# A change to a kernel

A Trainium2 kernel in raw Bass. Each change is traced through the code before it is run; then its result is given, and at the end why.

## The inputs

From the reference program:

~~~python
kernel_name = 'mk_decoder_postln_d1_seqx_r4_81aeb2'
~~~

The reference program's inputs, by name, type and shape:

~~~text
x: float32 [8, 112, 256]
ctx_1024: float32 [8, 375, 256]
mask_1x1xSxS2_ik0: int32 [1, 1, 112, 375]
L0_attn_w_qkv: float32 [256, 3072]
L0_attn_w_out: float32 [1024, 256]
L0_attn_b_out: float32 [256]
L0_xattn_Wq: float32 [256, 256]
L0_xattn_bq: float32 [256]
L0_xattn_Wk: float32 [256, 256]
L0_xattn_bk: float32 [256]
L0_xattn_Wv: float32 [256, 256]
L0_xattn_bv: float32 [256]
L0_xattn_Wo: float32 [256, 256]
L0_xattn_bo: float32 [256]
L0_ffn_up: float32 [8, 512, 256]
L0_ffn_gate: float32 [8, 512, 256]
L0_ffn_down: float32 [8, 256, 512]
L0_ffn_router: float32 [8, 256]
L0_ffn_w_up_s: float32 [512, 256]
L0_ffn_w_gate_s: float32 [512, 256]
L0_ffn_w_down_s: float32 [256, 512]
~~~

## The kernel

This version passes the check below. Parts that the changes do not touch are left out, as marked.

~~~python
from contextlib import ExitStack
import concourse.bass as bass
from concourse import mybir
dt = mybir.dt
F32, F32R, BF16, I32, U32 = dt.float32, dt.float32r, dt.bfloat16, dt.int32, dt.uint32
ALU = mybir.AluOpType
ACT = mybir.ActivationFunctionType
AX = mybir.AxisListType
B, S, C = 8, 112, 256
KC = C // 128
H = 16
D1 = 64
INNER = H * D1
G1 = 4
S2 = 375
KT = 3
SK = S2 // KT
D2 = C // H
VP = 32
E, HID = 8, 512
HT = HID // 128
T = B * S
TILE = 128
ROUTED_TILES = (T - E) // TILE + E
EPS = 1e-5
MASKED = 1e30
S2P = S2 + 1
PAIRS_H = H // 2
PARTS_K, PARTS_Q = (0, 1, 0, 1), (0, 0, 1, 1)
STACK_DMAS = len(PARTS_K) * 2
LAG = 3
PT_RING = 8
PAIRS = B // 2
def build(nc, a, out):
    ctx = ExitStack()
    with ctx:
        def sb(name, shape, d=F32):
            return ctx.enter_context(nc.sbuf_tensor(name, shape, d))
        def sem(name):
            return ctx.enter_context(nc.semaphore(name))
        def sems(name, n):
            return [sem(f"{name}_{j}") for j in range(n)]
        bank = [ctx.enter_context(nc.psum_tensor(f"bank{j}", [128, 512], F32)) for j in range(8)]
        slots_x = nc.dram_tensor("slots_x", (ROUTED_TILES * TILE, C), F32, kind="Internal").ap()
        slots_y = nc.dram_tensor("slots_y", (ROUTED_TILES * TILE, C), F32, kind="Internal").ap()
        k_parts = nc.dram_tensor("k_parts", (2, 2, C, S2P), F32, kind="Internal").ap()
        q_parts = nc.dram_tensor("q_parts", (2, 2, C, S), F32, kind="Internal").ap()
        ident = sb("ident", [128, 128])
        minus_half = sb("minus_half", [S, 1])
        xres = sb("xres", [S, B, C])
        x2T = sb("x2T", [128, KC, T])
        wx = sb("wx", [128, 4, KC, C])
        cols = sb("cols", [128, 2, KC])
# ... lines 54 to 61 left out
        dns = sb("dns", [128, HT, C])
        zeros = sb("zeros", [128, C])
        UG, DN = KC * 2 * HID, HT * C
        ARENA = E * (UG + DN)
        with ExitStack() as upper:
            upper.enter_context(nc.sbuf_tensor("lower_half", [128, ARENA // 2], F32))
            kst = upper.enter_context(nc.sbuf_tensor("kst", [128, 2, PAIRS_H, S2P], F32R))
            qst = upper.enter_context(nc.sbuf_tensor("qst", [128, 2, PAIRS_H, S], F32R))
            p2_more = upper.enter_context(nc.sbuf_tensor("p2_more", [S, 4, S2], F32))
            pT2 = upper.enter_context(nc.sbuf_tensor("pT2", [128, PT_RING, KT, S], F32))
        arena = sb("arena", [128, ARENA])
        top = [0]
        def carve(n):
            top[0] += n
            assert top[0] <= ARENA // 2 or top[0] - n >= ARENA // 2 and top[0] <= ARENA
            return arena[:, top[0] - n:top[0]]
        wout = carve(INNER // 128 * C).rearrange("p (k n) -> p k n", n=C)
        v1 = [carve(INNER)[0:S] for _ in range(2)]
# ... lines 80 to 109 left out
        on2T = sb("on2T", [128, KC, S])
        mask_i = sb("mask_i", [S, S2], I32)
        mask0 = sb("mask0", [S, S2])
        allm = sb("allm", [S, 1])
# ... lines 114 to 121 left out
        ones = sb("ones", [S, 128])
        logit = sb("logit", [S, B, E])
        top8 = sb("top8", [S, B, 8])
        tidx = sb("tidx", [S, B, 8], U32)
        choice = sb("choice", [S, B])
        onehot = sb("onehot", [S, B, E])
        incl = sb("incl", [S, B, E])
        cnt = sb("cnt", [128, B + 1, E])
        fills = sb("fills", [128, E, 7])
        ntile = sb("ntile", [128, E])
        ends = sb("ends", [128, E + 1])
        pos = sb("pos", [S, B, E])
        slotf = sb("slotf", [S, B])
        slot = sb("slot", [S, B], U32)
        steps7 = sb("steps7", [128, 7])
        eidx = sb("eidx", [128, E])
        tiles_i = sb("tiles_i", [1, ROUTED_TILES])
        past = sb("past", [1, ROUTED_TILES, E - 1])
        expertf = sb("expertf", [1, ROUTED_TILES])
        expert = sb("expert", [1, ROUTED_TILES], I32)
        xs = sb("xs", [128, 2, C])
        xsT = sb("xsT", [128, 2, KC, 128])
        hr = mid[:, 0, 0:2 * HID].rearrange("p (b n) -> p b n", b=2)
        hrT = sb("hrT", [128, 2, HT, 128])
        gr = p2_all[:, 2 * C:2 * C + HID]
        yr = p2_all[:, 0:2 * C].rearrange("p (b n) -> p b n", b=2)
        ysh = v2_all[0:S, 0:B * C].rearrange("p (b n) -> p b n", b=B)
        ygat = xres
        mv3 = sb("mv3", [S, B, 2])
        st3 = sb("st3", [S, B, 6])
        ve3 = sb("ve3", [S, B])
        rs3 = sb("rs3", [S, B])
        pause = sem("pause")
        consts = sem("consts")
        w_loaded = {n: sem(f"w_{n}") for n in ("v", "q", "k", "out", "x", "small", "mask", "shared")}
        w_experts = sem("w_experts")
        xT_loaded = sems("xT_loaded", 2)
        zeroed = sem("zeroed")
        proj1 = sems("proj1", 6)
        evac1 = sems("evac1", 6)
        scores1 = sems("scores1", 4)
# ... lines 163 to 194 left out
        x2t_pe, x2t_sb = sem("x2t_pe"), sem("x2t_sb")
        s_logit, s_route, s_incl, s_eload = sem("s_logit"), sem("s_route"), sem("s_incl"), sem("s_eload")
        sh_gu, sh_g, sh_h, sh_y, sh_ysb = (sem(n) for n in ("sh_gu", "sh_g", "sh_h", "sh_y", "sh_ysb"))
        scattered, gathered = sem("scattered"), sem("gathered")
        xs_loaded, ys_stored = sems("xs_loaded", 2), sems("ys_stored", 2)
        xst_pe, xst_sb, gu_pe, g_sb, h_sb, ht_pe, ht_sb, yr_pe, yr_sb = (
            sem(n) for n in ("xst_pe", "xst_sb", "gu_pe", "g_sb", "h_sb", "ht_pe", "ht_sb", "yr_pe", "yr_sb"))
        fin, ve3s, rstd3, done3, stored = sem("fin"), sem("ve3s"), sem("rstd3"), sem("done3"), sem("stored")
        PE_S1, PE_J1, PE_T1, PE_U1, PE_W1 = bank[0:2], bank[2:4], bank[4], bank[5:7], bank[7]
        PE_S2, PE_T2, PE_V2, PE_M2, PE_J2 = bank[0:3], bank[3:5], bank[5], bank[6], bank[7]
        def head1(g, n):
            return 2 * G1 * (g // 2) + 2 * n + g % 2
        def heads_done(b, h):
            return b * (H // 4) + (h // 4 + 1)
        def over_batches(eng, step):
            for p in range(2):
                step(p, p, 0, p == 0, False)
            with eng.Fori(1, PAIRS - 1) as i:
                for p in range(2):
                    step(i * 2 + p, p, i, False, False)
            for p in range(2):
                step(B - 2 + p, p, PAIRS - 1, False, p == 1)
        def late(b):
            return isinstance(b, int) and b >= B - 2
        def wait_ring(eng, h, b, first):
            if h >= PT_RING:
                eng.wait_ge(pv2, 4 * b + (h - PT_RING) // 4 + 1)
            elif not first:
                eng.wait_ge(pv2, 4 * b + (h + H - PT_RING) // 4 + 1 - 4)
        ROUTE_ONEHOT, ROUTE_SLOTS, ROUTE_EXPERTS = 4, 21, 24
        block = ctx.enter_context(nc.Block())
        @block.sync
        def _(sp):
            for p in range(2):
                sp.dma_start(xT[p], a["xT"][p]).then_inc(xT_loaded[p], 16)
            for n, part in (("v", 2), ("q", 0), ("k", 1)):
                cut = slice(part * INNER, (part + 1) * INNER)
                sp.dma_start(wqkv[:, :, cut], a["wqkv"][:, :, cut]).then_inc(w_loaded[n], 16)
            sp.dma_start(wout, a["wout"]).then_inc(w_loaded["out"], 16)
            sp.dma_start(xres[:], a["x"]).then_inc(w_loaded["x"], 16)
            for j, n in enumerate(("b_out", "bv", "bo")):
                sp.dma_start(rows[:, j, :], a[n].to_broadcast([128, C])).then_inc(w_loaded["small"], 16)
            sp.dma_start(mask_i[:], a["mask"]).then_inc(w_loaded["mask"], 16)
            sp.dma_start(cols[:, 0, :], a["bq"]).then_inc(w_loaded["small"], 16)
            sp.dma_start(cols[:, 1, :], a["bk"]).then_inc(w_loaded["small"], 16)
            sp.dma_start(routerT[:], a["router"]).then_inc(w_loaded["small"], 16)
            for j, n in enumerate(("wq", "wk", "wv", "wo")):
                sp.dma_start(wx[:, j], a[n]).then_inc(w_loaded["small"], 16)
            for p in range(2):
                sp.dma_start(ctxT[:, p], a["ctxT"][p]).then_inc(ctx_loaded[p], 16)
            sp.dma_start(ugs[:], a["ug"][E]).then_inc(w_loaded["shared"], 16)
            sp.dma_start(dns[:], a["dn"][E]).then_inc(w_loaded["shared"], 16)
            def load_xT(b, p, i):
                sp.wait_ge(proj1[5], b - 1)
                sp.dma_start(xT[p], a["xT"][b]).then_inc(xT_loaded[p], 16)
            with sp.Fori(1, PAIRS) as i:
                for p in range(2):
                    load_xT(i * 2 + p, p, i)
            sp.wait_ge(consts, 3)
            for t in range(ROUTED_TILES):
                sp.dma_start(slots_x[t * TILE:(t + 1) * TILE, :], zeros[:]).then_inc(zeroed, 16)
            def stack(b, p, early):
                sp.wait_ge(q_lo, b + 1)
                sp.dma_start(q_parts[p].rearrange("c (m x) n -> x c m n", x=128), q_hl[:].bitcast(F32)).then_inc(q_stored, 16)
                sp.wait_ge(k_lo, b * KC + KC)
                sp.dma_start(k_parts[p].rearrange("c (m x) n -> x c m n", x=128), k_hl[:].bitcast(F32)).then_inc(k_stored, 16)
                if not early:
                    sp.wait_ge(scores2[3], heads_done(b - 2, H - 1))
                    sp.sem_inc(pause, 1)
                for parts, parts_stored, held, dst, loaded in ((PARTS_Q, q_stored, q_parts, qst, qst_loaded),
                                                               (PARTS_K, k_stored, k_parts, kst, kst_loaded)):
                    sp.wait_ge(parts_stored, (b + 1) * 16)
                    by_head = held[p].rearrange("c (h a r) n -> c a r h n", a=2, r=D2)
                    for copy in range(4):
                        for odd in range(2):
                            to = 64 * odd + D2 * copy
                            sp.dma_start(dst[to:to + D2, p].bitcast(F32), by_head[parts[copy], odd]).then_inc(loaded[p], 16)
            def load_ctx(b, p):
                sp.wait_ge(v_pe, (b - 2) * KT + KT)
                sp.dma_start(ctxT[:, p], a["ctxT"][b]).then_inc(ctx_loaded[p], 16)
            def stage2(b, p, i, first, last):
                if not late(b):
                    load_ctx(b + 2, p)
                    stack(b + 2, p, False)
                if p == 0:
                    sp.dma_start(ug[:, bass.ds(i, 1)], a["ug"][bass.ds(i, 1)].rearrange("e p k n -> p e k n")).then_inc(w_experts, 16)
                else:
                    sp.dma_start(dn[:, bass.ds(i, 1)], a["dn"][bass.ds(i, 1)].rearrange("e p k n -> p e k n")).then_inc(w_experts, 16)
            sp.wait_ge(proj1[5], B)
            for p in range(2):
                stack(p, p, True)
            sp.wait_ge(wout1, B)
            over_batches(sp, stage2)
            sp.wait_ge(pv2, 4 * B)
            for e in range(E // 2, E):
                sp.dma_start(ug[:, e], a["ug"][e]).then_inc(w_experts, 16)
                sp.dma_start(dn[:, e], a["dn"][e]).then_inc(w_experts, 16)
            def load_tile(t, p, first):
                if not first:
                    sp.wait_ge(xst_pe, t - 1)
                sp.dma_start(xs[:, p], slots_x[bass.ds(t * TILE, TILE), :]).then_inc(xs_loaded[p], 16)
            def store_tile(t, p):
                sp.wait_ge(yr_sb, t + 1)
                sp.dma_start(slots_y[bass.ds(t * TILE, TILE), :], yr[:, p]).then_inc(ys_stored[p], 16)
            sp.wait_ge(scattered, 16 * B)
            for p in range(2):
                load_tile(p, p, True)
            with sp.Fori(0, ROUTED_TILES // 2 - 1) as i:
                for p in range(2):
                    load_tile(i * 2 + 2 + p, p, False)
                    store_tile(i * 2 + p, p)
            for p in range(2):
                store_tile(ROUTED_TILES - 2 + p, p)
            for b in range(B):
                sp.wait_ge(done3, b + 1)
                sp.dma_start(out[b], ygat[:, b]).then_inc(stored, 16)
            sp.wait_ge(stored, 16 * B)
        @block.gpsimd
        def _(g):
            g.memset(ident[:], 0.0).then_inc(consts, 1)
            g.memset(minus_half[:], -0.5).then_inc(consts, 1)
            g.memset(zeros[:], 0.0).then_inc(consts, 1)
            g.wait_ge(consts, 3)
            g.affine_select(out=ident[:], in_=ident[:], compare_op=ALU.not_equal, fill=1.0, base=0,
                            pattern=[[-1, 128]], channel_multiplier=1).then_inc(consts, 1)
            g.wait_ge(consts, 4)
            g.memset(k_hl[:, :, :, S2:S2P].bitcast(F32), 0.0).then_inc(consts, 1)
            g.wait_ge(consts, 5)
            g.memset(ones[:], 1.0).then_inc(consts, 1)
            g.memset(v2_all[:], 0.0).then_inc(v2_ones, 1)
            g.wait_ge(v2_ones, 1)
            g.memset(v2[:, :, :, :, D2:D2 + 1], 1.0).then_inc(v2_ones, 1)
            g.wait_ge(consts, 6)
            g.affine_select(out=upto[:], in_=ones[:, 0:S], compare_op=ALU.is_ge, fill=0.0, base=0,
                            pattern=[[1, S]], channel_multiplier=-1).then_inc(consts, 1)
            g.iota(steps7[:], pattern=[[TILE, 7]], base=0, channel_multiplier=0,
                   allow_small_or_imprecise_dtypes=True).then_inc(consts, 1)
            g.iota(eidx[:], pattern=[[1, E]], base=0, channel_multiplier=0,
                   allow_small_or_imprecise_dtypes=True).then_inc(consts, 1)
            g.iota(tiles_i[:], pattern=[[1, ROUTED_TILES]], base=0, channel_multiplier=0,
                   allow_small_or_imprecise_dtypes=True).then_inc(consts, 1)
            g.wait_ge(w_loaded["x"], 16)
            g.wait_ge(w_loaded["small"], 16 * 10)
            def copy_x1(b, p, first):
                g.wait_ge(x1_done, b + 1)
                if not first:
                    g.wait_ge(x1t_pe, b - 1)
                    g.wait_ge(xb2, b - 1)
                g.sem_inc(pause, 1)
                g.tensor_copy(x1c[:, p], xres[:, b]).then_inc(x1c_done, 1)
            def split_q(b, first):
                g.wait_ge(q_sb, b + 1)
                if not first:
                    g.wait_ge(q_stored, b * 16)
                g.sem_inc(pause, 1)
                g.tensor_copy(q_hl[:, 0], qf[:]).then_inc(q_hi, 1)
                g.wait_ge(q_hi, b + 1)
                g.tensor_tensor(q_hl[:, 1], qf[:], q_hl[:, 0].bitcast(F32), ALU.subtract).then_inc(q_lo, 1)
            def stage1(b, p, i, first, last):
                if not (isinstance(b, int) and b < 2):
                    g.wait_ge(y1, b - 1)
                g.tensor_tensor(xb[:, p], xres[:, b], rows[0:S, 0], ALU.add).then_inc(xb1, 1)
                if last:
                    copy_x1(0, 0, True)
                    split_q(0, True)
                g.wait_ge(ve1, b + 1)
                g.tensor_tensor(rstd[:, p:p + 1], veps[:, p:p + 1], minus_half[:], ALU.pow).then_inc(rstd1, 1)
            over_batches(g, stage1)
            def stage2(b, p, i, first, last):
                g.wait_ge(x1c_done, b + 1)
                if not (isinstance(b, int) and b < 2):
                    g.wait_ge(y2, b - 1)
                g.tensor_tensor(xb[:, p], x1c[:, p], rows[0:S, 2], ALU.add).then_inc(xb2, 1)
                if not late(b):
                    copy_x1(b + 2, p, False)
                    split_q(b + 2, False)
                if not first:
                    tail(b - 1, 1 - p)
            def tail(b, p):
                g.wait_ge(ve2, b + 1)
                g.tensor_tensor(rstd[:, p:p + 1], veps[:, p:p + 1], minus_half[:], ALU.pow).then_inc(rstd2, 1)
                g.wait_ge(x2_done, b + 1)
                g.sem_inc(pause, 1)
                g.tensor_copy(xres[:, b], x2c[:, p]).then_inc(x2_kept, 1)
            copy_x1(1, 1, True)
            split_q(1, False)
            over_batches(g, stage2)
            tail(B - 1, 1)
            g.wait_ge(s_route, ROUTE_SLOTS)
            g.wait_ge(zeroed, 16 * ROUTED_TILES)
            g.wait_ge(x2_kept, B)
            for b in range(B):
                g.indirect_dma_start(slots_x, bass.IndirectOffsetOnAxis(slot[:, b:b + 1], 0), xres[:, b], None).then_inc(scattered, 16)
            for p in range(2):
                g.wait_ge(ys_stored[p], 16 * (ROUTED_TILES // 2))
            for b in range(B):
                g.indirect_dma_start(ygat[:, b], None, slots_y, bass.IndirectOffsetOnAxis(slot[:, b:b + 1], 0)).then_inc(gathered, 16)
            for b in range(B):
                g.wait_ge(ve3s, b + 1)
                g.tensor_tensor(rs3[:, b:b + 1], ve3[:, b:b + 1], minus_half[:], ALU.pow).then_inc(rstd3, 1)
        @block.tensor
        def _(pe):
            pe.wait_ge(consts, 4)
            def project1(c, b, p, i, first):
                if c == 0:
                    pe.wait_ge(xT_loaded[p], (i + 1) * 16)
                if first and c in (0, 2, 4):
                    pe.wait_ge(w_loaded["vqk"[c // 2]], 16)
                if c >= 2:
                    pe.wait_ge(evac1[c - 2], b + 1)
                elif not first:
                    pe.wait_ge(evac1[c + 4], b)
                J = PE_J1[c % 2]
                if c < 2:
                    for k in range(KC):
# ... lines 410 to 431 left out
            def turn(g, b, first):
                pe.wait_ge(norm1[g], b + 1)
                if g >= 1:
                    pe.wait_ge(pt1[g - 1], b + 1)
                elif not first:
                    pe.wait_ge(pt1[3], b)
                for n in range(G1):
                    mm = pe.transpose(PE_T1[0:S, n * S:(n + 1) * S], p1[g][:, n, :], ident[0:S, 0:S])
                mm.then_inc(turn1[g], 1)
            def value1(g, b, p, first):
                pe.wait_ge(pt1[g], b + 1)
                if g == 0:
                    pe.wait_ge(evac1[1], b + 1)
                if g % 2 == 0 and not first:
                    pe.wait_ge(ot1[g // 2], b)
                for n in range(G1):
                    h = head1(g, n)
                    col = (h // 2 % 4) * S
                    mm = pe.matmul(PE_U1[g // 2][64 * (h % 2):64 * (h % 2) + 64, col:col + S],
                                   v1[p][:, h * D1:(h + 1) * D1], pT1[g % 2][:, n, :], start=True, stop=True)
                mm.then_inc(pv1[g], 1)
# ... lines 453 to 464 left out
            M = PE_M2
            def turn_x1(b, p, M=PE_M2):
                pe.wait_ge(x1c_done, b + 1)
                for k in range(KC):
                    mm = pe.transpose(M[:, k * S:(k + 1) * S], x1c[:, p, k * 128:(k + 1) * 128], ident[0:S, 0:S])
                mm.then_inc(x1t_pe, 1)
            def project_q(b, p, M=PE_M2):
                pe.wait_ge(x1t_sb, b + 1)
                for m in range(KC):
                    for k in range(KC):
                        mm = pe.matmul(M[:, m * S:(m + 1) * S], wx[:, 0, k, m * 128:(m + 1) * 128], x1T[:, k, :],
                                       start=(k == 0), stop=(k == KC - 1))
                mm.then_inc(q_pe, 1)
# ... lines 478 to 489 left out
            def project_v(t, b, p, J=PE_J2):
                if J is PE_J2:
                    if t == 0:
                        pe.wait_ge(k_lo, b * KC + KC)
                    else:
                        pe.wait_ge(v_sb, b * KT + t)
                for k in range(KC):
                    mm = pe.matmul(J[0:SK, 0:C], ctxT[:, p, k, t * SK:(t + 1) * SK], wx[:, 2, k, :],
                                   start=(k == 0), stop=(k == KC - 1))
                mm.then_inc(v_pe, 1)
# ... lines 500 to 557 left out
            def turn2_(h, b, first):
                pe.wait_ge(exp2[h % 4], heads_done(b, h))
                if h >= 2:
                    pe.wait_ge(pt2[(h - 2) % 4], heads_done(b, h - 2))
                elif not first:
                    pe.wait_ge(pt2[(H - 2 + h) % 4], heads_done(b - 1, H - 2 + h))
                else:
                    pe.wait_ge(k_lo, 2 * KC)
                for t in range(KT):
                    mm = pe.transpose(PE_T2[h % 2][0:SK, t * S:(t + 1) * S], p2[h % 8][:, t * SK:(t + 1) * SK], ident[0:S, 0:S])
                mm.then_inc(turn2[h % 4], 1)
# ... lines 569 to 581 left out
            def turn_o(b):
                pe.wait_ge(ot2, b + 1)
                for n in range(4):
                    mm = pe.transpose(M[0:S, n * 128:(n + 1) * 128], oT2[:, n, :], ident[:])
                mm.then_inc(on_pe, 1)
            def turn_on(b):
                pe.wait_ge(on_sb, b + 1)
                for k in range(KC):
                    mm = pe.transpose(M[:, k * S:(k + 1) * S], o2[:, k * 128:(k + 1) * 128], ident[0:S, 0:S])
                mm.then_inc(ont_pe, 1)
            def out2(b):
                pe.wait_ge(ont_sb, b + 1)
                for k in range(KC):
                    mm = pe.matmul(M[0:S, 0:C], on2T[:, k, :], wx[:, 3, k, :], start=(k == 0), stop=(k == KC - 1))
                mm.then_inc(wo_pe, 1)
            def turn_x2(b, p):
                pe.wait_ge(x2_done, b + 1)
                for k in range(KC):
                    mm = pe.transpose(M[:, k * S:(k + 1) * S], x2c[:, p, k * 128:(k + 1) * 128], ident[0:S, 0:S])
                mm.then_inc(x2t_pe, 1)
# ... lines 602 to 609 left out
                def turn_x1_next():
                    if isinstance(b, int) and b < 2:
                        pe.wait_ge(q_sb, b + 2)
                    else:
                        pe.wait_ge(x2t_sb, b - 1)
                    turn_x1(b + 2, p)
                def turn_o_prev():
                    if late(b):
                        pe.wait_ge(x2t_sb, b - 1)
                    else:
                        pe.wait_ge(q_sb, b + 3)
                    turn_o(b - 1)
# ... lines 622 to 660 left out
            for grp in range(2):
                for m in range(HT):
# ... lines 663 to 665 left out
                        for k in range(KC):
                            mm = pe.matmul(bank[2 + 2 * (n_gu % 2) + part][:, 0:4 * S],
                                           ugs[:, k, part * HID + m * 128:part * HID + (m + 1) * 128],
                                           x2T[:, k, grp * 4 * S:(grp + 1) * 4 * S], start=(k == 0), stop=(k == KC - 1))
                    mm.then_inc(sh_gu, 1)
                    n_gu += 1
                    if n_gu == 1:
                        pe.wait_ge(s_route, ROUTE_ONEHOT)
                        pe.matmul(bank[1][0:S, 0:B * E], upto[:], onehot[:].rearrange("p b e -> p (b e)"), start=True, stop=True)
                        pe.matmul(bank[1][:, B * E:2 * B * E], ones[:], onehot[:].rearrange("p b e -> p (b e)"),
                                  start=True, stop=True).then_inc(s_incl, 1)
                pe.wait_ge(sh_h, n_gu)
                for n in range(4):
                    b = grp * 4 + n
                    if b >= 2:
                        pe.wait_ge(sh_ysb, b - 1)
                    for m in range(HT):
                        mm = pe.matmul(bank[6 + b % 2][0:S, 0:C], hTs[:, m, n * S:(n + 1) * S], dns[:, m, :],
                                       start=(m == 0), stop=(m == HT - 1))
                    mm.then_inc(sh_y, 1)
            pe.wait_ge(s_route, ROUTE_EXPERTS)
            pe.wait_ge(w_experts, 32 * E)
            pe.wait_ge(sh_ysb, B)
            XB, GB, UB, HB, YB = bank[0], bank[2:4], bank[4:6], bank[1], bank[6]
            def head_tile(t, p, i, first):
                pe.wait_ge(xs_loaded[p], (i + 1) * 16)
                if not first:
                    pe.wait_ge(xst_sb, t)
                for k in range(KC):
                    mm = pe.transpose(XB[:, k * 128:(k + 1) * 128], xs[:, p, k * 128:(k + 1) * 128], ident[:])
                mm.then_inc(xst_pe, 1)
            def gate_up(t, p, e, early):
                pe.wait_ge(xst_sb, t + 1)
                if not early:
                    pe.wait_ge(h_sb, t - 1)
                for part, bk in ((0, GB[p]), (1, UB[p])):
                    for k in range(KC):
                        mm = pe.matmul(bk[:, :], xsT[:, p, k, :], ug[:, e, k, part * HID:(part + 1) * HID],
                                       start=(k == 0), stop=(k == KC - 1))
                mm.then_inc(gu_pe, 1)
            def turn_h(t, p, first):
                pe.wait_ge(h_sb, t + 1)
                if not first:
                    pe.wait_ge(ht_sb, t)
                for m in range(HT):
                    mm = pe.transpose(HB[:, m * 128:(m + 1) * 128], hr[:, p, m * 128:(m + 1) * 128], ident[:])
                mm.then_inc(ht_pe, 1)
            def down(t, p, e, first):
                pe.wait_ge(ht_sb, t + 1)
                if not first:
                    pe.wait_ge(yr_sb, t)
                for m in range(HT):
                    mm = pe.matmul(YB[:, 0:C], hrT[:, p, m, :], dn[:, e, m, :], start=(m == 0), stop=(m == HT - 1))
                mm.then_inc(yr_pe, 1)
            def expert_of(t):
                return pe.value_load(expert[0:1, bass.ds(t, 1)], min_val=0, max_val=E - 1)
            last = ROUTED_TILES - 1
            head_tile(0, 0, 0, True)
            e = expert_of(0)
            gate_up(0, 0, e, True)
            head_tile(1, 1, 0, False)
            gate_up(1, 1, expert_of(1), True)
            turn_h(0, 0, True)
            head_tile(2, 0, 1, False)
            down(0, 0, expert_of(0), True)
            def step(t, p, i):
                gate_up(t + 1, 1 - p, expert_of(t + 1), False)
                turn_h(t, p, False)
                head_tile(t + 2, p, i + 1, False)
                down(t, p, expert_of(t), False)
            with pe.Fori(0, (ROUTED_TILES - 4) // 2) as i:
                step(i * 2 + 1, 1, i)
                step(i * 2 + 2, 0, i + 1)
            t = last - 2
            step(t, t % 2, t // 2)
            gate_up(last, 1, expert_of(last), False)
            turn_h(last - 1, 0, False)
            down(last - 1, 0, expert_of(last - 1), False)
            turn_h(last, 1, False)
            down(last, 1, expert_of(last), False)
        @block.scalar
        def _(act):
            def evac_v(c, b, p, first):
                act.wait_ge(proj1[c], b + 1)
                if not first:
                    act.wait_ge(pv1[3], b - 1)
                act.activation(v1[p][:, 512 * c:512 * (c + 1)], PE_J1[c][0:S, :], ACT.Copy).then_inc(evac1[c], 1)
            def exps(g, b, first):
                act.wait_ge(max1[g], b + 1)
                if not first:
                    act.wait_ge(turn1[g], b)
                for n in range(G1):
                    h = G1 * g + n
                    e = act.activation(p1[g][:, n, :], PE_S1[g % 2][0:S, n * S:(n + 1) * S], ACT.Exp,
                                       bias=nm1[:, h:h + 1], accum_out=rs1[:, h:h + 1])
                e.then_inc(exp1[g], 1)
            def evac_o(half, b, p, early):
                act.wait_ge(pv1[2 * half + 1], b + 1)
                if half == 0 and not early:
                    act.wait_ge(wout1, b - 1)
                act.activation(oT1[p][:, 4 * half:4 * half + 4, :],
                               PE_U1[half][:, 0:4 * S].rearrange("p (k n) -> p k n", k=4), ACT.Copy).then_inc(ot1[half], 1)
            def evac_k(m, b, first, J=PE_J2):
                act.wait_ge(k_pe, b * KC + (m + 1))
                if m == 0 and not first:
                    act.wait_ge(k_stored, b * 16)
                act.activation(k_hl[:, 0, m, 0:S2], J[:, 0:S2], ACT.Identity, bias=cols[:, 1, m:m + 1]).then_inc(k_hi, 1)
            def turn_evac(kind, b, p, M=PE_M2):
                if kind == "x1":
                    act.wait_ge(x1t_pe, b + 1)
                    act.activation(x1T[:], M[:, 0:KC * S].rearrange("p (k n) -> p k n", k=KC), ACT.Copy).then_inc(x1t_sb, 1)
                if kind == "on":
                    act.wait_ge(ont_pe, b + 1)
                    act.activation(on2T[:], M[:, 0:KC * S].rearrange("p (k n) -> p k n", k=KC), ACT.Copy).then_inc(ont_sb, 1)
                if kind == "x2":
                    act.wait_ge(x2t_pe, b + 1)
                    act.activation(x2T[:, :, bass.ds(b * S, S)], M[:, 0:KC * S].rearrange("p (k n) -> p k n", k=KC),
                                   ACT.Copy).then_inc(x2t_sb, 1)
# ... lines 784 to 804 left out
            def exps2(h, b):
                act.wait_ge(max2[h % 4], heads_done(b, h))
                act.activation(p2[h % 8], p2[h % 8], ACT.Exp, bias=nm2[:, h:h + 1], scale=-1.0).then_inc(exp2[h % 4], 1)
            def evac_pt(h, b, first):
                act.wait_ge(turn2[h % 4], heads_done(b, h))
                wait_ring(act, h, b, first)
                act.activation(pT2[0:SK, h % PT_RING], PE_T2[h % 2][0:SK, 0:KT * S].rearrange("p (k n) -> p k n", k=KT),
                               ACT.Copy).then_inc(pt2[h % 4], 1)
# ... lines 813 to 836 left out
            turn_evac("on", B - 1, 1)
            turn_evac("x2", B - 1, 1)
            for n in range(2 * HT):
                act.wait_ge(sh_gu, n + 1)
                if n >= 1:
                    act.wait_ge(sh_h, n)
                act.activation(gs[:], bank[2 + 2 * (n % 2)][:, 0:4 * S], ACT.Silu).then_inc(sh_g, 1)
            def tile(t, p, first):
                act.wait_ge(gu_pe, t + 1)
                if not first:
                    act.wait_ge(h_sb, t)
                act.activation(gr[:], bank[2 + p][:], ACT.Silu).then_inc(g_sb, 1)
                act.wait_ge(ht_pe, t + 1)
                act.activation(hrT[:, p], bank[1][:].rearrange("p (k n) -> p k n", k=HT), ACT.Copy).then_inc(ht_sb, 1)
            def tile_ahead(t, p):
                act.wait_ge(gu_pe, t + 2)
                act.wait_ge(h_sb, t + 1)
                act.activation(gr[:], bank[2 + 1 - p][:], ACT.Silu).then_inc(g_sb, 1)
                act.wait_ge(ht_pe, t + 1)
                act.activation(hrT[:, p], bank[1][:].rearrange("p (k n) -> p k n", k=HT), ACT.Copy).then_inc(ht_sb, 1)
            act.wait_ge(gu_pe, 1)
            act.wait_ge(sh_h, 2 * HT)
            act.activation(gr[:], bank[2][:], ACT.Silu).then_inc(g_sb, 1)
            tile_ahead(0, 0)
            with act.Fori(0, (ROUTED_TILES - 2) // 2) as i:
                tile_ahead(i * 2 + 1, 1)
                tile_ahead(i * 2 + 2, 0)
            act.wait_ge(ht_pe, ROUTED_TILES)
            act.activation(hrT[:, 1], bank[1][:].rearrange("p (k n) -> p k n", k=HT), ACT.Copy).then_inc(ht_sb, 1)
        @block.vector
        def _(v):
            def evac_qk(c, b, p, first):
                v.wait_ge(proj1[c], b + 1)
                if not first:
                    v.wait_ge(scores1[3], b - 1)
                dst = (qT if c < 4 else kT)[p][:, 4 * (c % 2):4 * (c % 2) + 4, :]
                v.tensor_scalar(dst, PE_J1[c % 2][:, 0:4 * S].rearrange("p (k n) -> p k n", k=4),
                                D1 ** -0.5 if c < 4 else 1.0, None, ALU.mult).then_inc(evac1[c], 1)
            def rowmax(g, b, first):
                v.wait_ge(scores1[g], b + 1)
                if not first:
                    v.wait_ge(exp1[g], b)
                v.tensor_reduce(nm1[:, G1 * g:G1 * g + G1], PE_S1[g % 2][0:S, 0:G1 * S].rearrange("p (k n) -> p k n", k=G1),
                                AX.X, ALU.max, negate=True).then_inc(max1[g], 1)
            def normalise(g, b):
                c = slice(G1 * g, G1 * g + G1)
                v.wait_ge(exp1[g], b + 1)
                v.reciprocal(rc1[:, c], rs1[:, c]).then_inc(rcp1, 1)
                v.wait_ge(rcp1, b * 4 + (g + 1))
                v.tensor_tensor(p1[g], p1[g], rc1[:, c].unsqueeze(2).to_broadcast([S, G1, S]), ALU.mult).then_inc(norm1[g], 1)
            def evac_pt(g, b, first):
                v.wait_ge(turn1[g], b + 1)
                if g >= 2:
                    v.wait_ge(pv1[g - 2], b + 1)
                elif not first:
                    v.wait_ge(pv1[g + 2], b)
                v.tensor_copy(pT1[g % 2], PE_T1[0:S, 0:G1 * S].rearrange("p (k n) -> p k n", k=G1)).then_inc(pt1[g], 1)
            def layernorm_a(src, done, added, b, p, sy, ss, sa, sv):
                v.wait_ge(done, b + 1)
                v.wait_ge(added, b + 1)
                v.tensor_tensor(ybuf[:, p], src, xb[:, p], ALU.add).then_inc(sy, 1)
                v.wait_ge(sy, b + 1)
                v.bn_stats(stats[:, p], ybuf[:, p]).then_inc(ss, 1)
                v.wait_ge(ss, b + 1)
                v.sem_inc(pause, 1)
                v.bn_aggr(mv[:, p], stats[:, p]).then_inc(sa, 1)
                v.wait_ge(sa, b + 1)
                v.tensor_scalar(veps[:, p:p + 1], mv[:, p, 1:2], EPS, None, ALU.add).then_inc(sv, 1)
            def ln1_a(b, p):
                layernorm_a(PE_W1[0:S, 0:C], wout1, xb1, b, p, y1, st1, ag1, ve1)
            def ln1_b(b, p):
                v.wait_ge(rstd1, b + 1)
                v.tensor_scalar(xres[:, b], ybuf[:, p], mv[:, p, 0:1], rstd[:, p:p + 1], ALU.subtract, ALU.mult).then_inc(x1_done, 1)
            def mask_bias():
                v.wait_ge(w_loaded["mask"], 16)
                v.tensor_scalar(mask0[:], mask_i[:], 0.0, None, ALU.is_equal).then_inc(prep, 1)
                v.wait_ge(prep, 1)
                v.tensor_reduce(allm[:], mask0[:], AX.X, ALU.min).then_inc(prep, 1)
                v.wait_ge(prep, 2)
                v.tensor_scalar(anym[:], allm[:], -1.0, 1.0, ALU.mult, ALU.add).then_inc(prep, 1)
                v.wait_ge(prep, 3)
                v.wait_ge(consts, 6)
                v.tensor_scalar(anyw[:], ones[:], anym[:], None, ALU.mult).then_inc(prep, 1)
                v.tensor_scalar(bias[:], mask0[:], anym[:], MASKED, ALU.mult, ALU.mult).then_inc(prep, 1)
            def query_scale():
                v.wait_ge(q_any, 1)
                v.tensor_scalar(qscale[:], PE_W1[:, 0:S], -D2 ** -0.5, None, ALU.mult).then_inc(prep, 1)
            def evac_q(b, first, M=PE_M2):
                v.wait_ge(q_pe, b + 1)
                if not first:
                    v.wait_ge(q_lo, b)
                for m in range(KC):
                    last = v.scalar_tensor_tensor(out=qf[:, m, :], in0=M[:, m * S:(m + 1) * S],
                                                  scalar=cols[:, 0, m:m + 1], in1=qscale[:], op0=ALU.add, op1=ALU.mult)
                last.then_inc(q_sb, 1)
            def split_k(m, b, J=PE_J2):
                v.wait_ge(k_hi, b * KC + (m + 1))
                v.scalar_tensor_tensor(out=k_hl[:, 1, m, 0:S2], in0=J[:, 0:S2], scalar=cols[:, 1, m:m + 1],
                                       in1=k_hl[:, 0, m, 0:S2].bitcast(F32), op0=ALU.add, op1=ALU.subtract).then_inc(k_lo, 1)
            def evac_v(t, b, p, first, J=PE_J2):
                v.wait_ge(v_pe, b * KT + (t + 1))
                if not first and t == 0:
                    v.wait_ge(pv2, 4 * b - 4)
                v.tensor_tensor(v2[:, p, t, :, 0:D2], J[0:SK, 0:C].rearrange("p (h d) -> p h d", h=H),
                                rows[0:SK, 1, :].rearrange("p (h d) -> p h d", h=H), ALU.add).then_inc(v_sb, 1)
            for c in range(2, 6):
                evac_qk(c, 0, 0, True)
# ... lines 944 to 987 left out
            def mask_and_max(h, b, p, first):
                v.wait_ge(scores2[h % 4], heads_done(b, h))
                if h >= 8:
                    v.wait_ge(turn2[h % 4], heads_done(b, h - 8))
                elif not first:
                    v.wait_ge(turn2[h % 4], heads_done(b - 1, h + 8))
                v.sem_inc(pause, 1)
                v.tensor_tensor_reduce(p2[h % 8], PE_S2[(h + p) % 3][0:S, 0:S2], bias[:], 1.0, 3e38, ALU.add, ALU.min,
                                       accum_out=nm2[:, h:h + 1]).then_inc(max2[h % 4], 1)
            def evac_pt2(h, b, first):
                v.wait_ge(turn2[h % 4], heads_done(b, h))
                wait_ring(v, h, b, first)
                v.tensor_copy(pT2[0:SK, h % PT_RING], PE_T2[h % 2][0:SK, 0:KT * S].rearrange("p (k n) -> p k n", k=KT)).then_inc(pt2[h % 4], 1)
            def evac_ot(b, first):
                v.wait_ge(pv2, 4 * b + 4)
                if not first:
                    v.wait_ge(on_pe, b)
                v.tensor_copy(oT2[:], PE_V2[:, 0:4 * S].rearrange("p (k n) -> p k n", k=4)).then_inc(ot2, 1)
            def normalise2(b):
                o = PE_M2[0:S, :].rearrange("p (h d) -> p h d", h=H)
                v.wait_ge(on_pe, b + 1)
                v.reciprocal(rc2[:].unsqueeze(2), o[:, :, D2:D2 + 1]).then_inc(rc_done, 1)
                v.wait_ge(rc_done, b + 1)
                v.tensor_tensor(o2[:].rearrange("p (h d) -> p h d", h=H), o[:, :, 0:D2],
                                rc2[:].unsqueeze(2).to_broadcast([S, H, D2]), ALU.mult).then_inc(on_sb, 1)
            def ln2_a(b, p):
                layernorm_a(PE_M2[0:S, 0:C], wo_pe, xb2, b, p, y2, st2, ag2, ve2)
            def ln2_b(b, p, early):
                v.wait_ge(rstd2, b + 1)
                if not early:
                    v.wait_ge(x2t_pe, b - 1)
                    v.wait_ge(x2_kept, b - 1)
                v.tensor_scalar(x2c[:, p], ybuf[:, p], mv[:, p, 0:1], rstd[:, p:p + 1], ALU.subtract, ALU.mult).then_inc(x2_done, 1)
# ... lines 1021 to 1053 left out
            n = [0]
            def chain(ins):
                n[0] += 1
                ins.then_inc(s_route, 1)
                v.wait_ge(s_route, n[0])
            v.wait_ge(s_logit, 1)
            chain(v.tensor_copy(logit[:], bank[0][0:S, 0:B * E].rearrange("p (b e) -> p b e", b=B)))
            for b in range(B):
                m = v.max(top8[:, b], logit[:, b])
            chain(m)
            for b in range(B):
                m = v.max_index(tidx[:, b], top8[:, b], logit[:, b])
            chain(m)
            v.wait_ge(consts, 10)
            chain(v.tensor_tensor(onehot[:], eidx[0:S].unsqueeze(1).to_broadcast([S, B, E]),
                                  tidx[:, :, 0:1].to_broadcast([S, B, E]), ALU.is_equal))
            assert n[0] == ROUTE_ONEHOT
            def shared_product(k):
                v.wait_ge(sh_g, k + 1)
                v.tensor_tensor(hTs[:, k % HT, :], gs[:], bank[3 + 2 * (k % 2)][:, 0:4 * S], ALU.mult).then_inc(sh_h, 1)
            shared_product(0)
            v.wait_ge(s_incl, 1)
            chain(v.tensor_copy(incl[:], bank[1][0:S, 0:B * E].rearrange("p (b e) -> p b e", b=B)))
            v.memset(cnt[:, 0, :], 0.0)
            chain(v.memset(ends[:, 0:1], 0.0))
            for b in range(B):
                chain(v.tensor_tensor(cnt[:, b + 1, :], bank[1][:, (B + b) * E:(B + b + 1) * E], cnt[:, b, :], ALU.add))
            shared_product(1)
            chain(v.tensor_tensor(fills[:], steps7[:].unsqueeze(1).to_broadcast([128, E, 7]),
                                  cnt[:, B, :].unsqueeze(2).to_broadcast([128, E, 7]), ALU.is_lt))
            chain(v.tensor_reduce(ntile[:], fills[:], AX.X, ALU.add))
            for e in range(E):
                if e == 0:
                    v.tensor_copy(ends[:, 1:2], ntile[:, 0:1]).then_inc(s_eload, 1)
                else:
                    v.wait_ge(s_eload, e)
                    v.tensor_tensor(ends[:, e + 1:e + 2], ends[:, e:e + 1], ntile[:, e:e + 1], ALU.add).then_inc(s_eload, 1)
            v.wait_ge(s_eload, E)
            chain(v.tensor_tensor(pos[:], incl[:], cnt[0:S, 0:B, :], ALU.add))
            chain(v.scalar_tensor_tensor(out=incl[:], in0=ends[0:S, 0:E].unsqueeze(1).to_broadcast([S, B, E]), scalar=float(TILE),
                                         in1=pos[:], op0=ALU.mult, op1=ALU.add))
            chain(v.tensor_tensor(pos[:], incl[:], onehot[:], ALU.mult))
            chain(v.tensor_reduce(slotf[:], pos[:], AX.X, ALU.add))
            chain(v.tensor_scalar(slot[:], slotf[:], -1.0, None, ALU.add))
            assert n[0] == ROUTE_SLOTS
            chain(v.tensor_tensor(past[:], tiles_i[:].unsqueeze(2).to_broadcast([1, ROUTED_TILES, E - 1]),
                                  ends[0:1, 1:E].unsqueeze(1).to_broadcast([1, ROUTED_TILES, E - 1]), ALU.is_ge))
            chain(v.tensor_reduce(expertf[:], past[:], AX.X, ALU.add))
            chain(v.tensor_copy(expert[:], expertf[:]))
            assert n[0] == ROUTE_EXPERTS
            def shared_sum(b):
                v.wait_ge(sh_y, b + 1)
                v.tensor_tensor(ysh[:, b], bank[6 + b % 2][0:S, 0:C], xres[:, b], ALU.add).then_inc(sh_ysb, 1)
            v.wait_ge(x2_kept, B)
            shared_product(2)
            shared_product(3)
            for b in range(4):
                shared_sum(b)
            for k in range(4, 8):
                if k == 4:
                    v.wait_ge(sh_y, 4)
                shared_product(k)
            for b in range(4, B):
                shared_sum(b)
            def evac_x(t, p, early):
                v.wait_ge(xst_pe, t + 1)
                if not early:
                    v.wait_ge(gu_pe, t - 1)
                v.tensor_copy(xsT[:, p], bank[0][:, 0:KC * 128].rearrange("p (k n) -> p k n", k=KC)).then_inc(xst_sb, 1)
            def product(t, p, early):
                v.wait_ge(g_sb, t + 1)
                if not early:
                    v.wait_ge(ht_pe, t - 1)
                v.tensor_tensor(hr[:, p], gr[:], bank[4 + p][:], ALU.mult).then_inc(h_sb, 1)
            def evac_y(t, p, i, early):
                v.wait_ge(yr_pe, t + 1)
                if not early:
                    v.wait_ge(ys_stored[p], i * 16)
                v.tensor_copy(yr[:, p], bank[6][:, 0:C]).then_inc(yr_sb, 1)
            evac_x(0, 0, True)
            product(0, 0, True)
            evac_x(1, 1, True)
            product(1, 1, True)
            evac_x(2, 0, False)
            evac_y(0, 0, 0, True)
            product(2, 0, False)
            evac_x(3, 1, False)
            evac_y(1, 1, 0, True)
            with v.Fori(1, (ROUTED_TILES - 2) // 2) as i:
                for p in range(2):
                    product(i * 2 + 1 + p, 1 - p, False)
                    evac_x(i * 2 + 2 + p, p, False)
                    evac_y(i * 2 + p, p, i, False)
            product(ROUTED_TILES - 1, 1, False)
            evac_y(ROUTED_TILES - 2, 0, ROUTED_TILES // 2 - 1, False)
            evac_y(ROUTED_TILES - 1, 1, ROUTED_TILES // 2 - 1, False)
            f = [0]
            def fchain(ins):
                f[0] += 1
                ins.then_inc(fin, 1)
                v.wait_ge(fin, f[0])
            def final(b):
                v.wait_ge(rstd3, b + 1)
                v.tensor_scalar(ygat[:, b], ysh[:, b], mv3[:, b, 0:1], rs3[:, b:b + 1], ALU.subtract, ALU.mult).then_inc(done3, 1)
            v.wait_ge(gathered, 16 * B)
            for b in range(B):
                fchain(v.tensor_tensor(ysh[:, b], ysh[:, b], ygat[:, b], ALU.add))
                fchain(v.bn_stats(st3[:, b], ysh[:, b]))
                fchain(v.bn_aggr(mv3[:, b], st3[:, b]))
                v.tensor_scalar(ve3[:, b:b + 1], mv3[:, b, 1:2], EPS, None, ALU.add).then_inc(ve3s, 1)
                if b >= 1:
                    final(b - 1)
            final(B - 1)
def kernel(**inputs):
    import numpy as np
    import concourse.bacc as bacc
    from concourse.bass_utils import run_bass_kernel_spmd
    g = {k: np.asarray(v) for k, v in inputs.items()}
    def tiles(w):
        return np.ascontiguousarray(w.reshape(-1, 128, w.shape[1]).transpose(1, 0, 2))
    def per_batch(x):
        return np.ascontiguousarray(x.transpose(0, 2, 1).reshape(B, KC, 128, -1).transpose(0, 2, 1, 3))
    gates = list(g["L0_ffn_gate"]) + [g["L0_ffn_w_gate_s"]]
    ups = list(g["L0_ffn_up"]) + [g["L0_ffn_w_up_s"]]
# ... lines 1178 to 1199 left out
    aps = {n: nc.dram_tensor("in_" + n, v.shape, dt.from_np(v.dtype), kind="ExternalInput").ap() for n, v in arrays.items()}
    out = nc.dram_tensor("out_x", (B, S, C), F32, kind="ExternalOutput").ap()
    build(nc, aps, out)
    r = run_bass_kernel_spmd(nc, [{"in_" + n: v for n, v in arrays.items()}], core_ids=[0])
    return r.results[0]["out_x"]
~~~

## The check

Each version is built for the chip and then run in the instruction-level simulator with its race detector on. The run must end, and the outputs must be finite and agree with the reference within bounds. A version can fail by a data race, a semaphore race, a deadlock, NaN or inf, wrong values, a read of memory that it has not written, or a refusal by the build. The simulator fills memory that was never written with NaN and refuses most reads of bytes that still belong to an earlier tile.

## Change 1, to the kernel above

~~~diff
--- before.py
+++ after.py
@@ -30,6 +30,8 @@
 STACK_DMAS = len(PARTS_K) * 2
 LAG = 3
 PT_RING = 8
+FEWEST_PAIRS = (T + 2 * TILE - 1) // (2 * TILE)
+EXTRA_PAIRS = ROUTED_TILES // 2 - FEWEST_PAIRS
 PAIRS = B // 2
 def build(nc, a, out):
     ctx = ExitStack()
@@ -139,6 +141,9 @@
         past = sb("past", [1, ROUTED_TILES, E - 1])
         expertf = sb("expertf", [1, ROUTED_TILES])
         expert = sb("expert", [1, ROUTED_TILES], I32)
+        taken = sb("taken", [1, EXTRA_PAIRS])
+        extraf = sb("extraf", [1, 1])
+        extra_i = sb("extra_i", [1, 1], I32)
         xs = sb("xs", [128, 2, C])
         xsT = sb("xsT", [128, 2, KC, 128])
         hr = mid[:, 0, 0:2 * HID].rearrange("p (b n) -> p b n", b=2)
@@ -221,7 +226,10 @@
                 eng.wait_ge(pv2, 4 * b + (h - PT_RING) // 4 + 1)
             elif not first:
                 eng.wait_ge(pv2, 4 * b + (h + H - PT_RING) // 4 + 1 - 4)
-        ROUTE_ONEHOT, ROUTE_SLOTS, ROUTE_EXPERTS = 4, 21, 24
+        ROUTE_ONEHOT, ROUTE_SLOTS, ROUTE_EXPERTS = 4, 21, 27
+        def routed_pairs(eng):
+            eng.wait_ge(s_route, ROUTE_EXPERTS)
+            return eng.value_load(extra_i[0:1, 0:1], min_val=0, max_val=EXTRA_PAIRS) + FEWEST_PAIRS
         block = ctx.enter_context(nc.Block())
         @block.sync
         def _(sp):
@@ -253,6 +261,8 @@
             sp.wait_ge(consts, 3)
             for t in range(ROUTED_TILES):
                 sp.dma_start(slots_x[t * TILE:(t + 1) * TILE, :], zeros[:]).then_inc(zeroed, 16)
+            for t in range(2 * FEWEST_PAIRS, ROUTED_TILES):
+                sp.dma_start(slots_y[t * TILE:(t + 1) * TILE, :], zeros[:]).then_inc(zeroed, 16)
             def stack(b, p, early):
                 sp.wait_ge(q_lo, b + 1)
                 sp.dma_start(q_parts[p].rearrange("c (m x) n -> x c m n", x=128), q_hl[:].bitcast(F32)).then_inc(q_stored, 16)
@@ -299,12 +309,13 @@
             sp.wait_ge(scattered, 16 * B)
             for p in range(2):
                 load_tile(p, p, True)
-            with sp.Fori(0, ROUTED_TILES // 2 - 1) as i:
+            pairs = routed_pairs(sp)
+            with sp.Fori(0, pairs - 1) as i:
                 for p in range(2):
                     load_tile(i * 2 + 2 + p, p, False)
                     store_tile(i * 2 + p, p)
             for p in range(2):
-                store_tile(ROUTED_TILES - 2 + p, p)
+                store_tile(pairs * 2 - 2 + p, p)
             for b in range(B):
                 sp.wait_ge(done3, b + 1)
                 sp.dma_start(out[b], ygat[:, b]).then_inc(stored, 16)
@@ -381,12 +392,14 @@
             over_batches(g, stage2)
             tail(B - 1, 1)
             g.wait_ge(s_route, ROUTE_SLOTS)
-            g.wait_ge(zeroed, 16 * ROUTED_TILES)
+            g.wait_ge(zeroed, 16 * (ROUTED_TILES + 2 * EXTRA_PAIRS))
             g.wait_ge(x2_kept, B)
             for b in range(B):
                 g.indirect_dma_start(slots_x, bass.IndirectOffsetOnAxis(slot[:, b:b + 1], 0), xres[:, b], None).then_inc(scattered, 16)
+            pairs = routed_pairs(g)
             for p in range(2):
-                g.wait_ge(ys_stored[p], 16 * (ROUTED_TILES // 2))
+                g.wait_ge(ys_stored[p], pairs * 16)
+            g.sem_inc(pause, 1)
             for b in range(B):
                 g.indirect_dma_start(ygat[:, b], None, slots_y, bass.IndirectOffsetOnAxis(slot[:, b:b + 1], 0)).then_inc(gathered, 16)
             for b in range(B):
@@ -683,7 +696,7 @@
                         mm = pe.matmul(bank[6 + b % 2][0:S, 0:C], hTs[:, m, n * S:(n + 1) * S], dns[:, m, :],
                                        start=(m == 0), stop=(m == HT - 1))
                     mm.then_inc(sh_y, 1)
-            pe.wait_ge(s_route, ROUTE_EXPERTS)
+            pairs = routed_pairs(pe)
             pe.wait_ge(w_experts, 32 * E)
             pe.wait_ge(sh_ysb, B)
             XB, GB, UB, HB, YB = bank[0], bank[2:4], bank[4:6], bank[1], bank[6]
@@ -719,7 +732,7 @@
                 mm.then_inc(yr_pe, 1)
             def expert_of(t):
                 return pe.value_load(expert[0:1, bass.ds(t, 1)], min_val=0, max_val=E - 1)
-            last = ROUTED_TILES - 1
+            last = pairs * 2 - 1
             head_tile(0, 0, 0, True)
             e = expert_of(0)
             gate_up(0, 0, e, True)
@@ -733,11 +746,10 @@
                 turn_h(t, p, False)
                 head_tile(t + 2, p, i + 1, False)
                 down(t, p, expert_of(t), False)
-            with pe.Fori(0, (ROUTED_TILES - 4) // 2) as i:
+            with pe.Fori(0, pairs - 2) as i:
                 step(i * 2 + 1, 1, i)
                 step(i * 2 + 2, 0, i + 1)
-            t = last - 2
-            step(t, t % 2, t // 2)
+            step(last - 2, 1, pairs - 2)
             gate_up(last, 1, expert_of(last), False)
             turn_h(last - 1, 0, False)
             down(last - 1, 0, expert_of(last - 1), False)
@@ -854,14 +866,15 @@
                 act.activation(gr[:], bank[2 + 1 - p][:], ACT.Silu).then_inc(g_sb, 1)
                 act.wait_ge(ht_pe, t + 1)
                 act.activation(hrT[:, p], bank[1][:].rearrange("p (k n) -> p k n", k=HT), ACT.Copy).then_inc(ht_sb, 1)
+            pairs = routed_pairs(act)
             act.wait_ge(gu_pe, 1)
             act.wait_ge(sh_h, 2 * HT)
             act.activation(gr[:], bank[2][:], ACT.Silu).then_inc(g_sb, 1)
             tile_ahead(0, 0)
-            with act.Fori(0, (ROUTED_TILES - 2) // 2) as i:
+            with act.Fori(0, pairs - 1) as i:
                 tile_ahead(i * 2 + 1, 1)
                 tile_ahead(i * 2 + 2, 0)
-            act.wait_ge(ht_pe, ROUTED_TILES)
+            act.wait_ge(ht_pe, pairs * 2)
             act.activation(hrT[:, 1], bank[1][:].rearrange("p (k n) -> p k n", k=HT), ACT.Copy).then_inc(ht_sb, 1)
         @block.vector
         def _(v):
@@ -1100,6 +1113,10 @@
                                   ends[0:1, 1:E].unsqueeze(1).to_broadcast([1, ROUTED_TILES, E - 1]), ALU.is_ge))
             chain(v.tensor_reduce(expertf[:], past[:], AX.X, ALU.add))
             chain(v.tensor_copy(expert[:], expertf[:]))
+            chain(v.tensor_tensor(taken[:], tiles_i[:].rearrange("a (n two) -> a n two", two=2)[:, FEWEST_PAIRS:, 0],
+                                  ends[0:1, E:E + 1].to_broadcast([1, EXTRA_PAIRS]), ALU.is_lt))
+            chain(v.tensor_reduce(extraf[:], taken[:], AX.X, ALU.add))
+            chain(v.tensor_copy(extra_i[:], extraf[:]))
             assert n[0] == ROUTE_EXPERTS
             def shared_sum(b):
                 v.wait_ge(sh_y, b + 1)
@@ -1139,14 +1156,15 @@
             product(2, 0, False)
             evac_x(3, 1, False)
             evac_y(1, 1, 0, True)
-            with v.Fori(1, (ROUTED_TILES - 2) // 2) as i:
+            pairs = routed_pairs(v)
+            with v.Fori(1, pairs - 1) as i:
                 for p in range(2):
                     product(i * 2 + 1 + p, 1 - p, False)
                     evac_x(i * 2 + 2 + p, p, False)
                     evac_y(i * 2 + p, p, i, False)
-            product(ROUTED_TILES - 1, 1, False)
-            evac_y(ROUTED_TILES - 2, 0, ROUTED_TILES // 2 - 1, False)
-            evac_y(ROUTED_TILES - 1, 1, ROUTED_TILES // 2 - 1, False)
+            product(pairs * 2 - 1, 1, False)
+            evac_y(pairs * 2 - 2, 0, pairs - 1, False)
+            evac_y(pairs * 2 - 1, 1, pairs - 1, False)
             f = [0]
             def fchain(ins):
                 f[0] += 1
~~~

### Trace

1. The hunks in order.
 - New constants `FEWEST_PAIRS`, `EXTRA_PAIRS`.
 - New SBUF tensors `taken` [1, EXTRA_PAIRS], `extraf` [1,1] and `extra_i` [1,1] I32.
 - `ROUTE_EXPERTS` goes from 24 to 27, with a helper `routed_pairs` (wait on `s_route`, then a `value_load`).
 - SP: extra zero DMAs into `slots_y` on `zeroed`, and a dynamic loop and tail for loads and stores.
 - GpSimd: a new `zeroed` total, a dynamic wait on `ys_stored`, and a `pause` increment.
 - PE: `pairs`, `last`, the loop bound, and the peeled `step`.
 - ACT: loop bound and the final `ht_pe` wait.
 - Vector: three more `chain` instructions, a dynamic loop, and the peeled tail.

2. Constants. T = 896, and ROUTED_TILES = 888//128 + 8 = 14. FEWEST_PAIRS = 1151//256 = 4 and EXTRA_PAIRS = 7 − 4 = 3. The tile total over experts lies between 7 and 14, so pairs must be ceil(total/2), from 4 to 7.

3. Does `taken` count that? `tiles_i` viewed as [1,7,2] and cut `[:, 4:, 0]` gives 8, 10, 12, shape [1,3], which matches `taken` and the broadcast of `ends[0:1, E:E+1]`. With total 7 or 8, 8 < 8 is false, extra 0, pairs 4. With 9 or 10, extra 1, pairs 5. With 14, all three hold, pairs 7. The value never leaves 0..3, the range given to `value_load`.

4. Are the operands of the new chain written and legal? `tiles_i` is covered by `v.wait_ge(consts, 10)`: the increments are 3, 4, 5, 6, then `upto`, `steps7`, `eidx`, `tiles_i`, which is 10. `ends[:, 8]` is covered by `v.wait_ge(s_eload, E)`. `taken`, `extraf` and `extra_i` each follow their producer through a `chain` wait, which matters since the Trainium skill's VectorE page says DRAIN does not make a same-engine read-after-write safe. All operands are in SBUF from partition 0. The last op is an F32 to I32 copy of a small integer, the same form as `expert`.

5. Does the count reach 27? Up to `ROUTE_ONEHOT` it is 4. Then `incl` 5, `ends` memset 6, eight `cnt` adds 14, `fills` 15, `ntile` 16, and five more to 21. Three for `expert` give 24, three new give 27. The assert after them holds. Only `chain` increments `s_route`, so waiting for 27 identifies the last copy, and `expert` (24) is covered as well.

6. Can the later threshold deadlock? In its routing part the Vector queue reaches 27 behind other engines only at `s_logit`, `consts`, `shared_product(0)`, `shared_product(1)` and `s_incl`. PE issues those matmul groups and the counts before `routed_pairs(pe)`. ACT runs its eight shared Silus before `routed_pairs(act)`. SP and GpSimd wait after `scattered` and after the scatters, which need only 21. No cycle arises.

7. The zero DMAs. The loop `range(8, 14)` adds 6 to 14, so `zeroed` ends at 20 × 16; GpSimd waits 16 × (14 + 6). That is the full total, which the DMA page of the Trainium skill requires before data can be taken as landed. `zeros` is ready after `sp.wait_ge(consts, 3)`.
 Could a later `store_tile` into tile 8 or above collide with its zeroing? SP stores only after `sp.wait_ge(scattered, 16 * B)`, and the scatters come after GpSimd's `zeroed` wait. The order is closed through that semaphore chain. Even if the gather is treated as reading all of `slots_y`, tiles 0..7 are always stored and 8..13 always zeroed.

8. SP by hand, pairs 4: tiles 0 and 1 load before `pairs` is read. i = 0..2 loads 2..7 and stores 0..5; the tail stores 6 and 7. Each `ys_stored[p]` ends at 64 = pairs × 16, GpSimd's wait. With 7: i = 0..5 loads to 13, stores to 11, the tail stores 12 and 13, end 112. The largest row start is 13 × 128, in bounds.

9. PE by hand, pairs 4, last 7. Peeled tiles: heads 0, 1, 2, gates 0, 1, down 0. Loop i = 0, 1: steps at t = 1, 2, 3, 4. Then `step(last - 2, 1, pairs - 2)` is step(5, 1, 2): gate 6 in slot 0, turn 5, head 7 with `xs_loaded[1]` ≥ (3+1)·16 = 64, which SP's fourth odd load reaches, and down 5. The tail does gate 7, turn 6, down 6, turn 7, down 7. With pairs 7 it is step(11, 1, 5), exactly the removed literals. `gu_pe`, `ht_pe` and `yr_pe` each end at 8 or 14. An odd `last - 2` always uses slot 1, so the literal parity is right.

10. ACT, pairs 4: `tile_ahead(0)`, then i = 0..2 covers t = 1..6, writing Silu of tiles 1..7 and `hrT` of 0..6. The final wait `ht_pe` ≥ 8 and `hrT[:, 1]` serve tile 7. `hrT` slot 1 is the slot `down(last, 1)` reads.

11. Vector, pairs 4: the constant prefix handles products 0..2, `evac_x` 0..3, `evac_y` 0..1. `Fori(1, 3)` gives products 3..6, `evac_x` 4..7, `evac_y` 2..5. The tail does product 7, `evac_y` 6 with `ys_stored[0]` ≥ 48 (stores 0, 2, 4), and 7 with `ys_stored[1]` ≥ 48 (stores 1, 3, 5). The middle trip i = 2 waits 32, after tiles 0 and 2. With 7 the loop is `Fori(1, 6)`, as before. Every producer count matches PE and SP.

12. Are skipped tiles ever gathered? Each `slot` is below 128 × total, and total ≤ 2 × pairs, so every gathered row was stored in this run. An odd total leaves one padding tile; its `expert` is at most 7 and its `slots_x` rows are zero.

13. `ygat` aliases `xres`. The gather's write follows both `ys_stored` waits. Those stores depend on PE tiles after `pe.wait_ge(sh_ysb, B)`, so Vector's `shared_sum` reads are done; the scatter reads are done through SP's `scattered` wait. The `pause` increment only separates the register waits from the indirect DMA, as in `copy_x1`, and nothing waits on `pause`.

14. Dynamic bounds: `value_load`, loop variables in waits and `bass.ds` are already in use on these queues in part; a loop end held as an expression and `value_load` on SP, ACT, Vector and GpSimd are new. The Trainium skill does not say how the builder treats them. Indices stay in range: `expert` at most 13, `slots_y` row start at most 1664. The three SBUF tensors add a few dozen bytes per partition; the total cannot be formed from the printed lines.

15. Weighing: no fault is found. The riskiest access is the gather from `slots_y` when fewer than 14 tiles run; `g.wait_ge(ys_stored[p], pairs * 16)` together with the `zeroed` total closes it. The remaining doubt is builder treatment of the dynamic loop ends. The forecast is a pass.

Verdict before the run: it passes the check (chance of passing: 85 in 100).

### Result

The version passed the check.

## Why change 1 passed

A near version was refused by the build:

~~~text
negative_wait: it waits on a semaphore against a negative constant, or a register that may be negative, for which a chip waits for ever: leave such a wait out: ['DVE_tmp_5882', 'DVE_tmp_5886', 'DVE_tmp_5891', 'PE_tmp_3433', 'PE_tmp_3447', 'PE_tmp_3450', 'SP_tmp_416']
~~~

From that version to this one (the hunks that bear on the fault; 3 others are left out):

~~~diff
--- before.py
+++ after.py
@@ -31,4 +31,6 @@
 LAG = 3
 PT_RING = 8
+FEWEST_PAIRS = (T + 2 * TILE - 1) // (2 * TILE)
+EXTRA_PAIRS = ROUTED_TILES // 2 - FEWEST_PAIRS
 PAIRS = B // 2
 def build(nc, a, out):
@@ -140,7 +142,7 @@
         expertf = sb("expertf", [1, ROUTED_TILES])
         expert = sb("expert", [1, ROUTED_TILES], I32)
-        taken = sb("taken", [1, ROUTED_TILES // 2])
-        pairsf = sb("pairsf", [1, 1])
-        pairs_i = sb("pairs_i", [1, 1], I32)
+        taken = sb("taken", [1, EXTRA_PAIRS])
+        extraf = sb("extraf", [1, 1])
+        extra_i = sb("extra_i", [1, 1], I32)
         xs = sb("xs", [128, 2, C])
         xsT = sb("xsT", [128, 2, KC, 128])
@@ -226,8 +228,7 @@
                 eng.wait_ge(pv2, 4 * b + (h + H - PT_RING) // 4 + 1 - 4)
         ROUTE_ONEHOT, ROUTE_SLOTS, ROUTE_EXPERTS = 4, 21, 27
-        FEWEST_PAIRS = -(-T // TILE // 2)
         def routed_pairs(eng):
             eng.wait_ge(s_route, ROUTE_EXPERTS)
-            return eng.value_load(pairs_i[0:1, 0:1], min_val=FEWEST_PAIRS, max_val=ROUTED_TILES // 2)
+            return eng.value_load(extra_i[0:1, 0:1], min_val=0, max_val=EXTRA_PAIRS) + FEWEST_PAIRS
         block = ctx.enter_context(nc.Block())
         @block.sync
@@ -1110,8 +1114,8 @@
             chain(v.tensor_reduce(expertf[:], past[:], AX.X, ALU.add))
             chain(v.tensor_copy(expert[:], expertf[:]))
-            chain(v.tensor_tensor(taken[:], tiles_i[:].rearrange("a (n two) -> a n two", two=2)[:, :, 0],
-                                  ends[0:1, E:E + 1].to_broadcast([1, ROUTED_TILES // 2]), ALU.is_lt))
-            chain(v.tensor_reduce(pairsf[:], taken[:], AX.X, ALU.add))
-            chain(v.tensor_copy(pairs_i[:], pairsf[:]))
+            chain(v.tensor_tensor(taken[:], tiles_i[:].rearrange("a (n two) -> a n two", two=2)[:, FEWEST_PAIRS:, 0],
+                                  ends[0:1, E:E + 1].to_broadcast([1, EXTRA_PAIRS]), ALU.is_lt))
+            chain(v.tensor_reduce(extraf[:], taken[:], AX.X, ALU.add))
+            chain(v.tensor_copy(extra_i[:], extraf[:]))
             assert n[0] == ROUTE_EXPERTS
             def shared_sum(b):
~~~

The easiest place to break was the set of waits that subtract from the loaded count. The near version's `routed_pairs` returned the loaded register with `min_val=FEWEST_PAIRS`, where `-(-T // TILE // 2)` is also 4.

The build refused it for `negative_wait`: a wait against "a register that may be negative". The message names registers, not lines. Its counts fit a floor of 0 for the loaded value, which is likely what the check assumed:

- Vector: 2·pairs − 2, 2·pairs − 1 and 16·(pairs − 1), three values, three DVE registers.
- PE, from `last = pairs * 2 - 1`: 2·pairs − 1, − 2 and − 3, three registers.
- SP, from `store_tile(pairs * 2 - 2 + p, p)`: only 2·pairs − 1, one register.
- ACT waits on `pairs * 2` and GpSimd on `pairs * 16`; neither engine is named.

This version loads only the extra count, from 0, and returns `value_load(...) + FEWEST_PAIRS`. With x ≥ 0 the smallest waits become 2x + 5, 2x + 6, 2x + 7 and 16x + 48, which cannot be negative. The `taken` slice `[:, FEWEST_PAIRS:, 0]` keeps the total the same. The deciding rule comes from the message. The near version's true count was already at least 4, so its waits would not have been negative at run time; not run.

On a chip. No chip run of this version is shown, and a pass in the simulator leaves that open.

The trace in hindsight. The forecast was right. Steps 8 to 11 decided it: the semaphore totals agree on all engines at 4 and at 7 pairs. They test true values only. No step asked whether the build can see that a wait such as 2·pairs − 3 is never negative, so the deciding line, `+ FEWEST_PAIRS`, was not named as a protection.

Step 14 left "how the builder treats them" open; the pass settles that for these loop ends, loads and waits.

Step 11 is false in "The middle trip i = 2": at pairs 4, `Fori(1, 3)` runs i = 1 and 2, so that is the last trip. Its "after tiles 0 and 2" holds for p = 0 only; p = 1 needs tiles 1 and 3.

Step 13's reason for the `pause` increment is a guess.

To carry over. When a fixed trip count becomes a loaded register, list each wait that subtracts from it and check that it stays non-negative with the loaded value at 0. Loading an excess from 0 and adding the constant minimum satisfied this build, where `min_val` alone did not.
